# A change to a kernel

A Trainium2 kernel in raw Bass. Each change is traced through the code before it is run; then its result is given, and at the end why.

## The inputs

From the reference program:

~~~python
kernel_name = 'mk_adaln_d2_jaxref_r8_97a993'
~~~

The reference program's inputs, by name, type and shape:

~~~text
L0_attn_seq: float32 [2, 1024, 128]
L0_attn_g_norm: float32 [128]
L0_attn_W_qkv: float32 [128, 3072]
L0_attn_W_out: float32 [1024, 128]
L0_attn_pm: float32 [2, 16, 16, 64]
L0_ffn_gate_w: float32 [64, 128]
L0_ffn_gate_bias: float32 [64]
L0_ffn_Wg: float32 [64, 88, 128]
L0_ffn_Wu: float32 [64, 88, 128]
L0_ffn_Wd: float32 [64, 128, 88]
L0_ffn_Sg: float32 [176, 128]
L0_ffn_Su: float32 [176, 128]
L0_ffn_Sd: float32 [128, 176]
L0_c: float32 [2, 128]
L0_wmod: float32 [128, 768]
L1_attn_norm_w: float32 [128]
L1_attn_op_w: float32 [128, 128]
L1_attn_op_b: float32 [128]
L1_attn_f_in_w: float32 [514, 64]
L1_attn_f_conv_w: float32 [384, 4]
L1_attn_f_conv_b: float32 [384]
L1_attn_f_dt_bias: float32 [2]
L1_attn_f_A_log: float32 [2]
L1_attn_f_D: float32 [2]
L1_attn_f_gnorm_w: float32 [128]
L1_attn_f_outp_w: float32 [64, 128]
L1_attn_b_in_w: float32 [514, 64]
L1_attn_b_conv_w: float32 [384, 4]
L1_attn_b_conv_b: float32 [384]
L1_attn_b_dt_bias: float32 [2]
L1_attn_b_A_log: float32 [2]
L1_attn_b_D: float32 [2]
L1_attn_b_gnorm_w: float32 [128]
L1_attn_b_outp_w: float32 [64, 128]
L1_ffn_w_router: float32 [128, 16]
L1_ffn_b_router: float32 [16]
L1_ffn_w1: float32 [512, 128]
L1_ffn_b1: float32 [512]
L1_ffn_w2: float32 [128, 512]
L1_ffn_b2: float32 [128]
L1_c: float32 [2, 128]
L1_wmod: float32 [128, 768]
~~~

## The kernel

This version passes the check below. Parts that the changes do not touch are left out, as marked.

~~~python
from contextlib import ExitStack
import numpy as np
import concourse.bass as bass
from concourse import mybir
F32 = mybir.dt.float32
F32R = mybir.dt.float32r
BF16 = mybir.dt.bfloat16
ALU = mybir.AluOpType
ACT = mybir.ActivationFunctionType
AX = mybir.AxisListType
P = 128
BATCH, SEQ = 2, 1024
TOK = BATCH * SEQ
TILES = TOK // P
BLK = 512
BLKS = TOK // BLK
# ... lines 17 to 27 left out
NST, HD = 128, 64
# ... lines 29 to 34 left out
def alloc(nc, ctx):
    def sb(name, shape, dt=F32):
        return ctx.enter_context(nc.sbuf_tensor(name, shape, dt))
    def ps(name, shape, dt=F32):
        return ctx.enter_context(nc.psum_tensor(name, shape, dt))
    def sem(name):
        return ctx.enter_context(nc.semaphore(name))
    return sb, ps, sem
def stage_modulation(nc, d, g):
    with ExitStack() as ctx:
        sb, ps, sem = alloc(nc, ctx)
        ct = sb("ct", [P, 2, BATCH])
        st = sb("st", [P, 2, BATCH])
        wmod = sb("wmod", [P, 2, 6 * P])
        mag = sb("mag", [P, 2, 2, BATCH])
        sgn = sb("sgn", [P, 2, 2, BATCH])
        mp = ps("mp", [P, 2, 6, BATCH])
        s_c, s_x, s_silu, s_mod, s_dve = sem("m_c"), sem("m_x"), sem("m_silu"), sem("m_mod"), sem("m_dve")
        block = ctx.enter_context(nc.Block())
        @block.sync
        def _(sp):
            sp.dma_start(ct[:, :, :], d["ct"]).then_inc(s_c, 16)
            sp.dma_start(wmod[:, :, :], d["wmod"]).then_inc(s_c, 16)
            sp.dma_start(g.X[:, :], d["xT"]).then_inc(s_x, 16)
            sp.dma_start(g.ident[:, :], d["ident"]).then_inc(s_x, 16)
            sp.dma_start(g.center[:, :], d["center"]).then_inc(s_x, 16)
            sp.dma_start(g.vecs[:, :], d["vecs"]).then_inc(s_x, 16)
            sp.wait_ge(s_x, 64)
        @block.scalar
        def _(act):
            act.wait_ge(s_c, 32)
            nc.scalar.activation(st[:, :, :], ct[:, :, :], ACT.Silu).then_inc(s_silu, 1)
            act.wait_ge(s_x, 64)
            nc.scalar.activation(g.onesr[:, :], g.ident[:, :], ACT.Identity, scale=0.0, bias=1.0)
        @block.tensor
        def _(pe):
            pe.wait_ge(s_silu, 1)
            for layer in range(2):
                for v in range(6):
                    mm = nc.tensor.matmul(mp[:, layer, v, :], wmod[:, layer, v * P:(v + 1) * P],
                                          st[:, layer, :], start=True, stop=True)
            mm.then_inc(s_mod, 1)
        @block.vector
        def _(dve):
            nc.vector.memset(g.mean_col[:, :], 1.0 / P).then_inc(s_dve, 1)
            nc.vector.memset(g.ones[:, :], 1.0).then_inc(s_dve, 1)
            nc.vector.memset(g.eps[:, 0:1], 1e-5).then_inc(s_dve, 1)
            nc.vector.memset(g.eps[:, 1:2], float(np.finfo(np.float32).eps)).then_inc(s_dve, 1)
            dve.wait_ge(s_mod, 1)
            nc.vector.tensor_copy(g.mod[:, :, :, :], mp[:, :, :, :]).then_inc(s_dve, 1)
            dve.wait_ge(s_dve, 5)
            for n, v in enumerate((1, 4)):
                nc.vector.tensor_scalar(g.mod[:, :, v, :], g.mod[:, :, v, :], 1.0, None, ALU.add).then_inc(s_dve, 1)
            gates = g.mod[:, :, 2:6:3, :]
            nc.vector.tensor_scalar(mag[:, :, :, :], gates, -1.0, None, ALU.mult).then_inc(s_dve, 1)
            nc.vector.tensor_scalar(sgn[:, :, :, :], gates, 0.0, 2.0, ALU.is_ge, ALU.mult).then_inc(s_dve, 1)
            dve.wait_ge(s_dve, 9)
            nc.vector.tensor_tensor(mag[:, :, :, :], mag[:, :, :, :], gates, ALU.max).then_inc(s_dve, 1)
            nc.vector.tensor_scalar(sgn[:, :, :, :], sgn[:, :, :, :], -1.0, None, ALU.add).then_inc(s_dve, 1)
            dve.wait_ge(s_dve, 11)
# ... lines 95 to 101 stand in the diff
        sb, ps, sem = alloc(nc, ctx)
        D, XN, SQ = (sb(tag + n, [P, TOK]) for n in ("D", "XN", "SQ"))
        ST, R = sb(tag + "ST", [P, norms, TILES]), sb(tag + "R", [P, norms, TILES])
        RH, RL = (sb(tag + n, [P, norms, TILES], F32R) for n in ("RH", "RL"))
        DH, DL = (sb(tag + n, [P, 2, BLK], F32R) for n in ("DH", "DL"))
        d_ps, ms_ps, r_ps = (ps(tag + n, [P, 2, BLK]) for n in ("d_ps", "ms_ps", "r_ps"))
        s_cent, s_d, s_sq, s_ms, s_root, s_inv = (sem(tag + n) for n in ("cent", "d", "sq", "ms", "root", "inv"))
        s_r, s_ap, s_h = (sem(tag + n) for n in ("r", "ap", "h"))
        s_dl = sem(tag + "dl")
        s_load = sem(tag + "load") if loads else None
        s_high = sem(tag + "high") if splits else None
        block = ctx.enter_context(nc.Block())
        TB = BLK // P
        RES = BLKS if residual else 0
        ORDER = [(0, b) for b in range(BLKS)]
        if rms:
            ORDER = [(0, 0), (0, 1), (0, 2), (0, 3), (1, 0), (1, 1), (1, 2), (1, 3)]
        def cols(b):
            return slice(b * BLK, (b + 1) * BLK)
        @block.sync
# ... lines 122 to 127 stand in the diff
        def _(pe):
            def mean_square(n, b):
                i = ORDER.index((n, b))
                pe.wait_ge(s_sq, i + 1)
                if i >= 2:
                    pe.wait_ge(s_root, i - 1)
                for t in range(TB):
                    at = slice(b * BLK + t * P, b * BLK + (t + 1) * P)
                    mm = nc.tensor.matmul(ms_ps[:, i % 2, t:t + 1], SQ[:, at], g.mean_col[:, :], start=True, stop=True)
                mm.then_inc(s_ms, 1)
            def broadcast(n, b):
                i = ORDER.index((n, b))
                if i >= 2:
                    pe.wait_ge(s_ap, i - 1)
# ... lines 142 to 145 left out
            for b in range(BLKS):
                if residual:
# ... lines 148 to 160 left out
        def _(act):
            nc.scalar.preload_act_table(ACT.Sqrt)
            def root(n, b):
                i = ORDER.index((n, b))
                act.wait_ge(s_ms, i + 1)
                nc.scalar.activation(ST[:, n, TB * b:TB * (b + 1)], ms_ps[:, i % 2, 0:TB], ACT.Sqrt,
                                     bias=(rms[1] if n else g.eps5)).then_inc(s_root, 1)
            def modulate(b):
                batch = b * BLK // SEQ
                act.wait_ge(s_ap, b + 1)
                nc.scalar.activation(g.H[:, cols(b)], XN[:, cols(b)], ACT.Identity,
                                     scale=g.mod[:, layer, scale, batch:batch + 1],
                                     bias=g.mod[:, layer, shift, batch:batch + 1]).then_inc(s_h, 1)
            done = 0
            for i, (n, b) in enumerate(ORDER):
# ... lines 176 to 186 left out
                if 4 <= i < 4 + len(splits):
                    if i == 4:
                        act.wait_ge(s_load, 16 * len(loads))
                    raw, high, _ = splits[i - 4]
                    nc.scalar.activation(high, raw, ACT.Copy).then_inc(s_high, 1)
            root(*ORDER[-1])
            for b in range(done, BLKS):
                modulate(b)
        @block.gpsimd
        def _(pool):
            for i, (n, b) in enumerate(ORDER):
                pool.wait_ge(s_inv, 4 * i + 3)
                if i >= 2:
                    pool.wait_ge(s_r, i - 1)
                nc.gpsimd.tensor_tensor(DL[:, i % 2, :].rearrange("p (t k) -> p t k", t=TB),
                                        g.ident[:, :].unsqueeze(1).broadcast_to([P, TB, P]),
                                        RL[:, n, TB * b:TB * (b + 1)].unsqueeze(2).broadcast_to([P, TB, P]),
                                        ALU.mult).then_inc(s_dl, 1)
        @block.vector
        def _(dve):
# ... lines 207 to 219 left out
            def apply(n, b):
                i = ORDER.index((n, b))
                dve.wait_ge(s_r, i + 1)
                if n == 0:
                    dve.wait_ge(s_d, RES + b + 1)
                    nc.vector.tensor_tensor(XN[:, cols(b)], D[:, cols(b)], r_ps[:, i % 2, :], ALU.mult).then_inc(s_ap, 1)
                else:
                    dve.wait_ge(s_h, b + 1)
                    nc.vector.scalar_tensor_tensor(out=g.U[:, cols(b)], in0=g.H[:, cols(b)], scalar=rms[0],
                                                   in1=r_ps[:, i % 2, :], op0=ALU.mult, op1=ALU.mult).then_inc(s_ap, 1)
            for i, (n, b) in enumerate(ORDER):
                if n == 0:
                    if residual and b == 0:
                        for c in range(BLKS):
                            batch = c * BLK // SEQ
                            nc.vector.scalar_tensor_tensor(out=g.X[:, cols(c)], in0=g.Y[:, cols(c)],
                                                           scalar=g.mod[:, residual[0], residual[1], batch:batch + 1],
# ... lines 237 to 243 left out
                if 5 <= i < 5 + len(splits):
                    raw, high, low = splits[i - 5]
# ... lines 246 to 251 left out
def attention_loads(d, g, sb):
# ... lines 253 to 260 left out
    loads = [(g.Y[:, :], d["wqk"]), (a.wv[:, :], d["wv"]), (a.wo[:, :, :], d["wo"]),
             (a.pmk[:, :, :], d["pmk"]), (a.maskb[:, :], d["maskb"]), (a.identb[:, :], d["identb"])]
    for par in range(2):
        for seg in range(SEGS):
            loads.append((a.V[SEG:KEYS, par, seg, :], d["pmv"]))
    wqk = g.Y[:, :].rearrange("p (a b) -> p a b", b=P)
    halves = [slice(0, PAIRS), slice(PAIRS, 2 * PAIRS)]
    splits = [(a.wv[:, :], a.wvh[:, :], a.wvl[:, :])] + [(wqk[:, h, :], a.wqkh[:, h, :], a.wqkl[:, h, :]) for h in halves]
    return a, loads, splits
def stage_attention(nc, d, g, a):
    with ExitStack() as ctx:
        sb, ps, sem = alloc(nc, ctx)
# ... lines 273 to 290 left out
        s_pm, s_gh, s_gl, s_cs = (sem("a_" + n) for n in ("pm", "gh", "gl", "cs"))
        s_qk, s_rot, s_sin, s_add = (sem("a_" + n) for n in ("qk", "rot", "sin", "add"))
        s_v, s_vev = sem("a_v"), sem("a_vev")
        s_sc, s_mx, s_nm, s_exp, s_sum, s_rc, s_pr = (sem("a_" + n) for n in ("sc", "mx", "nm", "exp", "sum", "rc", "pr"))
        s_tr, s_ptev, s_av, s_oev, s_y, s_yev = (sem("a_" + n) for n in ("tr", "ptev", "av", "oev", "y", "yev"))
# ... lines 296 to 308 left out
        block = ctx.enter_context(nc.Block())
        @block.sync
        def _(sp):
            def load(n, par):
                src = d["cs"][bass.ds(n, 1), :, :].rearrange("o p n -> (o p) n")
                if not (isinstance(n, int) and n < 1):
                    sp.wait_ge(s_add, (n - 1) * ROPES + 1)
                sp.dma_start(cs[:, par, :, :].rearrange("p a b -> p (a b)"), src).then_inc(s_cs, 16)
            def first():
                load(0, 0)
            def body(it, par, which):
                if which != "last":
                    load(it + 1, 1 - par)
            loops(sp, body, first, noop)
        @block.tensor
        def _(pe):
# ... lines 325 to 370 left out
            def project_v(n, par, v):
# ... lines 372 to 376 left out
                nc.tensor.matmul(v_bank[:, :], Gh[:, par, toks], wvl[:, cols], start=False, stop=True).then_inc(s_v, 1)
# ... lines 378 to 425 left out
        def _(dve):
            def low_block(n, par):
                dve.wait_ge(s_gh, n + 1)
                if not (isinstance(n, int) and n < 2):
                    dve.wait_ge(s_v, (n - 1) * (VH // 2))
# ... lines 431 to 450 left out
            def softmax_b(it, u):
                U = it * UNITS + u
                dve.wait_ge(s_exp, U + 1)
                nc.vector.tensor_reduce(SM[:, u % 2, :], PR[:, u % 4, :, :], AX.X, ALU.add).then_inc(s_sum, 1)
                dve.wait_ge(s_sum, U + 1)
# ... lines 456 to 511 left out
        def _(act):
# ... lines 513 to 527 left out
            def take_v(n, par, v):
                act.wait_ge(s_v, n * (VH // 2) + v + 1)
# ... lines 530 to 543 left out
            def high_block(n, par):
                if not (isinstance(n, int) and n < 2):
                    act.wait_ge(s_v, (n - 1) * (VH // 2))
# ... lines 547 to 578 left out
def stage_route(nc, d, g, r, e):
    with ExitStack() as ctx:
        sb, ps, sem = alloc(nc, ctx)
# ... lines 582 to 590 left out
        SP = sb("SP", [P, TILES, 2, EXPERTS])
        lg = ps("lg", [P, 2, TILES // 2, EXPERTS])
        rt = ps("rt", [P, 2, 4, P])
        s_lg, s_sig, s_v, s_tr, s_ev, s_hh = (sem("r_" + n) for n in ("lg", "sig", "v", "tr", "ev", "hh"))
        block = ctx.enter_context(nc.Block())
        @block.sync
        def _(sp):
            for k in range(RING):
                sp.dma_start(e.W[:, k, :, :].rearrange("p a b -> p (a b)"), d["w4"][k]).then_inc(e.s_ld[k], 16)
        @block.tensor
        def _(pe):
            for t in range(TILES):
                mm = nc.tensor.matmul(lg[:, t // 8, t % 8, :], g.H[:, t * P:(t + 1) * P], gate[:, :], start=True, stop=True)
                if t % 8 == 7:
                    mm.then_inc(s_lg, 1)
            pe.wait_ge(s_v, ROUTE_STEPS)
            for q in range(TILES // 4):
                if q >= 2:
                    pe.wait_ge(s_ev, q - 1)
                for t in range(4):
                    mm = nc.tensor.transpose(rt[:, q % 2, t, :], SP[:, 4 * q + t, :, :], g.ident[:, :])
                mm.then_inc(s_tr, 1)
        @block.gpsimd
        def _(pool):
            for b in range(BLKS):
                cols = slice(b * BLK, (b + 1) * BLK)
                pool.wait_ge(s_hh, b + 1)
                nc.gpsimd.tensor_tensor(g.Hl[:, cols], g.H[:, cols], g.Hh[:, cols], ALU.subtract)
            for n in range(AHEAD):
                pool.wait_ge(e.s_wh, n + 1)
                nc.gpsimd.tensor_tensor(e.WL[:, n, :, :], e.W[:, n, 0:3, :], e.WH[:, n, 0:3, :], ALU.subtract).then_inc(e.s_wl, 1)
        @block.scalar
        def _(act):
            nc.scalar.preload_act_table(ACT.Sigmoid)
            for h in range(2):
                act.wait_ge(s_lg, h + 1)
                nc.scalar.activation(SC[:, 8 * h:8 * h + 8, :], lg[:, h, :, :], ACT.Sigmoid).then_inc(s_sig, 1)
            for b in range(BLKS):
                cols = slice(b * BLK, (b + 1) * BLK)
                nc.scalar.activation(g.Hh[:, cols], g.H[:, cols], ACT.Copy).then_inc(s_hh, 1)
            for n in range(AHEAD):
                act.wait_ge(e.s_ld[n], 16)
                nc.scalar.activation(e.WH[:, n, :, :], e.W[:, n, :, :], ACT.Copy).then_inc(e.s_wh, 1)
            for q in range(TILES // 4):
                act.wait_ge(s_tr, q + 1)
                nc.scalar.activation(g.RT[:, q * BLK:(q + 1) * BLK].rearrange("p (t k) -> p t k", t=4),
                                     rt[:, q % 2, :, :], ACT.Copy).then_inc(s_ev, 1)
        @block.vector
        def _(dve):
            n = 0
            def step(ins, wait=True):
                nonlocal n
                ins.then_inc(s_v, 1)
                n += 1
                if wait:
                    dve.wait_ge(s_v, n)
# ... lines 647 to 689 left out
def stage_experts(nc, d, g, e):
# ... lines 691 to 694 left out
    with ExitStack() as ctx:
        sb, ps, sem = alloc(nc, ctx)
        W, WH, WL = e.W, e.WH, e.WL
        zero = sb("zero", [P, BLK], BF16)
        SG, TT = (sb(n, [P, 2, BLK]) for n in ("SG", "TT"))
        HH = sb("HH", [P, 4, BLK])
        HHh, HHl = (sb(n, [P, 4, BLK], F32R) for n in ("HHh", "HHl"))
        g_ps, u_ps, rb_ps, acc = (ps(n, [P, 2, BLK]) for n in ("g_ps", "u_ps", "rb_ps", "acc"))
        s_ld, s_wh, s_wl = e.s_ld, e.s_wh, e.s_wl
        s_z, s_g, s_u, s_rb, s_silu, s_t, s_hh, s_hi, s_lo, s_down, s_out = (
            sem("e_" + n) for n in ("z", "g", "u", "rb", "silu", "t", "hh", "hi", "lo", "down", "out"))
        def runs(eng, body):
            for half in range(2):
                n0 = half * CHUNKS
                def one(i, k):
                    body(half, i * RING + (n0 + k), (n0 + k) % RING, i + (n0 + k) // RING,
# ... lines 711 to 718 left out
        def cols(half, tb):
            return slice((half * TBS + tb) * BLK, (half * TBS + tb + 1) * BLK)
# ... lines 721 to 724 left out
        block = ctx.enter_context(nc.Block())
        @block.sync
        def _(sp):
            def body(half, n, k, uses, c):
                if early(n, RING):
                    return
                sp.wait_ge(s_wl, n - (RING - 1))
                sp.dma_start(W[:, k, :, :].rearrange("p a b -> p (a b)"),
                             d["w4"][bass.ds(n - half * CHUNKS, 1), :, :].rearrange("o p n -> (o p) n")).then_inc(s_ld[k], 16)
            runs(sp, body)
        @block.gpsimd
        def _(pool):
            def body(half, n, k, uses, c):
                if early(n, AHEAD):
                    return
                pool.wait_ge(s_wh, n + 1)
                nc.gpsimd.tensor_tensor(WL[:, k, :, :], W[:, k, 0:3, :], WH[:, k, 0:3, :], ALU.subtract).then_inc(s_wl, 1)
            runs(pool, body)
        @block.tensor
        def _(pe):
# ... lines 745 to 752 left out
            def open_sums(half):
                if half == 0:
# ... lines 755 to 759 left out
            def body(half, n, k, uses, c):
                for tb in range(TBS):
# ... lines 762 to 765 left out
                    hi, lo = g.Hh[:, cols(half, tb)], g.Hl[:, cols(half, tb)]
# ... lines 767 to 772 left out
                    if not shared(c):
                        if not early(U, 2):
                            pe.wait_ge(s_hh, U - 1)
                        nc.tensor.matmul(rb_ps[:, tb, :], WH[:, k, 3, :], g.RT[:, cols(half, tb)],
                                         start=True, stop=True).then_inc(s_rb, 1)
                    if c == 1 and tb == 0:
                        open_sums(half)
# ... lines 780 to 785 left out
        def _(act):
# ... lines 787 to 797 left out
            def take_sums(half):
                act.wait_ge(s_down, (half + 1) * CHUNKS * TBS)
                for tb in range(TBS):
                    nc.scalar.activation(g.Y[:, cols(half, tb)], acc[:, tb, :], ACT.Copy).then_inc(s_out, 1)
            def body(half, n, k, uses, c):
                for tb in range(TBS):
# ... lines 804 to 812 left out
                    if tb == 0 and c == 1 and half == 1:
# ... lines 814 to 818 left out
        def _(dve):
            nc.vector.memset(zero[:, :], 0.0).then_inc(s_z, 1)
            def low(U, j):
                dve.wait_ge(s_hi, U + 1)
                if not early(U, 4):
                    dve.wait_ge(s_down, U - 3)
                nc.vector.tensor_tensor(HHl[:, j, :], HH[:, j, :], HHh[:, j, :], ALU.subtract).then_inc(s_lo, 1)
            def body(half, n, k, uses, c):
                for tb in range(TBS):
                    U, j = n * TBS + tb, (2 * k + tb) % 4
                    dve.wait_ge(s_silu, U + 1)
                    dve.wait_ge(s_u, U + 1)
                    nc.vector.tensor_tensor(TT[:, tb, :], SG[:, tb, :], u_ps[:, tb, :], ALU.mult).then_inc(s_t, 1)
                    if not early(U, 1):
                        low(U - 1, (j - 1) % 4)
                    dve.wait_ge(s_t, U + 1)
                    if shared(c):
                        nc.vector.tensor_copy(HH[:, j, :], TT[:, tb, :]).then_inc(s_hh, 1)
                    else:
                        dve.wait_ge(s_rb, U + 1 - half * SHARED_UNITS)
                        nc.vector.tensor_tensor(HH[:, j, :], TT[:, tb, :], rb_ps[:, tb, :], ALU.mult).then_inc(s_hh, 1)
            runs(dve, body)
            low(ALL * TBS - 1, 3)
def stage_moe(nc, d, g, r):
    with ExitStack() as ctx:
        sb, _, _ = alloc(nc, ctx)
        g.RT = sb("RT", [P, TOK], F32R)
        g.Hh, g.Hl = sb("Hh", [P, TOK], F32R), sb("Hl", [P, TOK], F32R)
        _, _, sem = alloc(nc, ctx)
        e = Shared()
        e.W = sb("W", [P, RING, 4, P])
        e.WH, e.WL = sb("WH", [P, RING, 4, P], F32R), sb("WL", [P, RING, 3, P], F32R)
        e.s_ld = [sem(f"e_ld{k}") for k in range(RING)]
        e.s_wh, e.s_wl = sem("e_wh"), sem("e_wl")
        stage_route(nc, d, g, r, e)
# ... lines 854 to 874 stand in the diff
        A = sb("A", [P, 4])
        shape = [P, TILES, 4]
        VV, NV, E, W1, DD, IZ, LN = (sb(n, shape) for n in ("VV", "NV", "E", "W1", "DD", "IZ", "LN"))
        job_ps = ps("job_ps", [P, 4, BLK])
# ... lines 879 to 886 stand in the diff
        block = ctx.enter_context(nc.Block())
        def blocks(eng, body):
            with eng.Fori(0, BATCH) as b:
# ... lines 890 to 904 stand in the diff
            nc.gpsimd.memset(U2[HD:P, 0, :, 0:4], 0.0).then_inc(s_pad, 1)
            nc.gpsimd.memset(U2[0:HD, 1, :, SEQ:W2], 0.0).then_inc(s_pad, 1)
            nc.gpsimd.memset(U2[HD:P, 1, :, SEQ - 1:W2], 0.0).then_inc(s_pad, 1)
            pool.wait_ge(s_pad, 4)
            nc.gpsimd.memset(U2[:, 0, :, 3 + SEQ:W2], 0.0).then_inc(s_pad, 1)
        @block.tensor
        def _(pe):
            for t in range(TILES):
# ... lines 913 to 921 stand in the diff
                pairs = 2 if c < 3 else 1
                for q in range(pairs):
                    wh, wl = ((wch[:, dr, q, c * P:(c + 1) * P], wcl[:, dr, q, c * P:(c + 1) * P]) if c < 3 else
                              (m.wzh[:, dr, :], m.wzl[:, dr, :]))
                    at = bass.ds(b * W2 + h * BLK + (base + q * FAR[dr]), BLK)
                    nc.tensor.matmul(job_ps[:, j % 4, :], wh, high[:, at], start=(q == 0), stop=False)
                    nc.tensor.matmul(job_ps[:, j % 4, :], wh, low[:, at], start=False, stop=False)
                    mm = nc.tensor.matmul(job_ps[:, j % 4, :], wl, high[:, at], start=False, stop=(q == pairs - 1))
                mm.then_inc(s_job, 1)
            blocks(pe, job)
            pe.wait_ge(s_v, PROJECT_STEPS)
            for k in range(2):
                for dr in range(DIRS):
                    nc.tensor.matmul(sum_ps[:, k, 2 * dr:2 * dr + 2, :], m.tri[:, 2 * dr + k, :],
                                     m.AA[:, :, 2 * dr:2 * dr + 2].rearrange("p t h -> p h t"), start=True, stop=True)
            nc.tensor.matmul(sum_ps[:, 2, :, :], g.ones[:, :], m.AA[:, :, :].rearrange("p t h -> p h t"),
                             start=True, stop=True).then_inc(s_sum, 1)
        @block.scalar
        def _(act):
            act.sem_inc(s_ev, 4)
# ... lines 942 to 950 stand in the diff
            nc.scalar.activation(E[:, :, :], NV[:, :, :], ACT.Exp).then_inc(s_act, 1)
            act.wait_ge(s_v, 4)
            nc.scalar.activation(LN[:, :, :], W1[:, :, :], ACT.Ln).then_inc(s_act, 1)
            nc.scalar.preload_act_table(ACT.Silu)
            def job(b, h, j, J):
                dr, c = j // 4, j % 4
                act.wait_ge(s_job, J + 1)
                at = bass.ds(b * SEQ + h * BLK, BLK)
                if c < 3:
                    nc.scalar.activation(m.XBC[:, dr, c, at], job_ps[:, j % 4, :], ACT.Silu, bias=cb[:, dr, c:c + 1]).then_inc(s_ev, 1)
                else:
                    nc.scalar.activation(m.SZ[:, dr, at], job_ps[:, j % 4, :], ACT.Silu).then_inc(s_ev, 1)
            blocks(act, job)
            act.wait_ge(s_sum, 1)
            nc.scalar.activation(m.EX[:, :, :, :], sum_ps[:, :, :, :], ACT.Exp).then_inc(s_act, 1)
        @block.vector
        def _(dve):
            n = 0
            def step(ins):
                nonlocal n
                ins.then_inc(s_v, 1)
                n += 1
                dve.wait_ge(s_v, n)
            for dr in range(DIRS):
                mm = nc.vector.tensor_tensor(wc[:, dr, :, :], cw[:, dr, :, :],
                                             wx[:, dr, :].unsqueeze(1).broadcast_to([P, 2, 3 * P]), ALU.mult)
# ... lines 977 to 985 stand in the diff
            step(nc.vector.tensor_scalar(NV[:, :, :], VV[:, :, :], -1.0, None, ALU.mult))
            step(nc.vector.tensor_tensor(NV[:, :, :], NV[:, :, :], VV[:, :, :], ALU.min))
            dve.wait_ge(s_act, 2)
            step(nc.vector.tensor_scalar(W1[:, :, :], E[:, :, :], 1.0, None, ALU.add))
            step(nc.vector.tensor_scalar(DD[:, :, :], W1[:, :, :], -1.0, None, ALU.add))
            step(nc.vector.tensor_scalar(IZ[:, :, :], DD[:, :, :], 0.0, None, ALU.is_equal))
            step(nc.vector.tensor_tensor(DD[:, :, :], DD[:, :, :], IZ[:, :, :], ALU.add))
            step(nc.vector.reciprocal(DD[:, :, :], DD[:, :, :]))
            dve.wait_ge(s_act, 3)
# ... lines 995 to 1003 left out
def stage_mamba_scan(nc, g, m):
    SEQS, STEPS = DIRS * BATCH, SEQ // P
    with ExitStack() as ctx:
        sb, ps, sem = alloc(nc, ctx)
# ... lines 1008 to 1013 left out
        DX, DS = sb("DX", [P, 2, 2, HD]), sb("DS", [P, 2, 2, HD])
        YT = sb("YT", [P, 2, 2, HD])
        HST, HD1 = sb("HST", [P, SEQS, 2, HD]), sb("HD1", [P, 2, 2, HD])
# ... lines 1017 to 1020 left out
        (s_z, s_cp, s_ar, s_t, s_d, s_ed, s_bt, s_gm, s_dx, s_ds, s_mt, s_y, s_y1, s_y2, s_h1, s_h2, s_yt, s_yev) = (
            sem("s_" + n) for n in ("z", "cp", "ar", "t", "d", "ed", "bt", "gm", "dx", "ds", "mt", "y", "y1", "y2", "h1",
                                    "h2", "yt", "yev"))
        block = ctx.enter_context(nc.Block())
        def early(U, n=2):
            return isinstance(U, int) and U < n
        def tile(i, q):
            dr, b = q // BATCH, q % BATCH
            return i + b * STEPS if dr == 0 else i * -1 + (b * STEPS + STEPS - 1)
# ... lines 1030 to 1043 left out
        def heads(i, q, kind):
            dr = q // BATCH
            return m.EX[:, kind, 2 * dr:2 * dr + 2, bass.ds(tile(i, q), 1)].broadcast_to([P, 2, HD])
        LAST = (STEPS - 1, SEQS - 1)
        @block.scalar
        def _(act):
            nc.scalar.preload_act_table(ACT.Exp)
            def copy(i, q, U):
                if not early(U, SEQS):
                    act.wait_ge(s_y, U - (SEQS - 1))
                nc.scalar.activation(CP[:, q, :, :], m.XBC[:, q // BATCH, :, at(i, q)], ACT.Copy).then_inc(s_cp, 1)
# ... lines 1055 to 1066 left out
            def take_y(i, q, U):
                act.wait_ge(s_yt, U + 1)
                nc.scalar.activation(m.YB[:, q // BATCH, at(i, q)], yt_ps[:, q % 2, 0, :], ACT.Copy).then_inc(s_yev, 1)
# ... lines 1070 to 1075 left out
        def _(pool):
            def decays(i, q, U):
                dr = q // BATCH
                if not early(U):
                    pool.wait_ge(s_d, U - 1)
                shape = [P, 2, P]
                nc.gpsimd.tensor_tensor(AR[:, q % 2, :, :], m.tri[:, 2 * dr, :].unsqueeze(1).broadcast_to(shape),
                                        m.AA[:, bass.ds(tile(i, q), 1), 2 * dr:2 * dr + 2].rearrange("p o h -> p h o")
                                        .broadcast_to(shape), ALU.mult).then_inc(s_ar, 1)
            def body(i, q, U):
                if early(U, 1):
                    decays(i, q, U)
                decays(*ahead(i, q), U + 1)
                pool.wait_ge(s_dx, U + 1)
                if not early(U):
                    pool.wait_ge(s_y, U - 1)
                nc.gpsimd.tensor_tensor(DS[:, q % 2, :, :], DX[:, q % 2, :, :], heads(i, q, 1), ALU.mult).then_inc(s_ds, 1)
                if early(U, SEQS):
                    pool.wait_ge(s_z, 1)
                if not early(U):
                    pool.wait_ge(s_h2, U - 1)
                nc.gpsimd.tensor_tensor(HD1[:, q % 2, :, :], HST[:, q, :, :], heads(i, q, 2), ALU.mult).then_inc(s_h1, 1)
            units(pool, body, lambda: None)
        @block.tensor
        def _(pe):
            def phase1(i, q, U):
                dr, k = q // BATCH, q % 2
# ... lines 1103 to 1110 left out
                nc.tensor.matmul(d_ps[:, k, 0:2, :], m.tri[:, 2 * dr + 1, :], AR[:, k, :, :], start=True, stop=True)
                nc.tensor.transpose(d_ps[:, k, 2, :], CP[:, q, 1, :], g.ident[:, :]).then_inc(s_d, 1)
            def phase2(i, q, U):
# ... lines 1114 to 1121 left out
                for h in range(2):
                    nc.tensor.matmul(y_ps[:, k, 0, h * HD:(h + 1) * HD], MT[:, k, h, :], DX[:, k, h, :], start=True, stop=True)
# ... lines 1124 to 1145 left out
        def _(dve):
            nc.vector.memset(HST[:, :, :, :], 0.0).then_inc(s_z, 1)
            def body(i, q, U):
                dr, k = q // BATCH, q % 2
                dve.wait_ge(s_t, U + 1)
                nc.vector.tensor_tensor(GM[:, k, :], t_ps[:, k, 1, :], m.tri[:, 2 * dr, :], ALU.mult).then_inc(s_gm, 1)
# ... lines 1152 to 1154 left out
                nc.vector.tensor_tensor(DX[:, k, :, :], t_ps[:, k, 0, :].rearrange("p (h c) -> p h c", h=2),
                                        m.DT[:, bass.ds(tile(i, q), 1), 2 * dr:2 * dr + 2].rearrange("p o h -> p h o")
                                        .broadcast_to([P, 2, HD]), ALU.mult).then_inc(s_dx, 1)
# ... lines 1158 to 1177 left out
def stage_mamba_output(nc, g, m):
    with ExitStack() as ctx:
        sb, ps, sem = alloc(nc, ctx)
        wp, op = m.wp, m.op
        YG = sb("YG", [P, DIRS, TOK])
        SQ = sb("oSQ", [P, 2, BLK])
        CAT = sb("CAT", [P, 2, BLK])
        ms_ps, r_ps = ps("oms", [P, 2, BLK]), ps("or", [P, 2, BLK])
        cat_ps, o_ps = ps("cat_ps", [P, 2, BLK]), ps("oo_ps", [P, 2, BLK])
        s_dl = sem("o_dl")
        s_g1, s_g2, s_sq, s_ms, s_st, s_r, s_b, s_yn, s_cat, s_cc, s_o, s_out = (
            sem("o_" + n) for n in ("g1", "g2", "sq", "ms", "st", "r", "b", "yn", "cat", "cc", "o", "out"))
        ITEMS = DIRS * BLKS
        TB = BLK // P
# ... lines 1192 to 1195 left out
        def cols(n):
            return slice((n // 2) * BLK, (n // 2 + 1) * BLK)
        def steps(*jobs):
            for i in range(ITEMS + 6):
                for job, lag in jobs:
                    if 0 <= i - lag < ITEMS:
                        job(i - lag)
        block = ctx.enter_context(nc.Block())
        @block.tensor
        def _(pe):
# ... lines 1206 to 1220 left out
            def project(n):
                blk, dr = n // 2, n % 2
                pe.wait_ge(s_yn, n + 1)
                if blk >= 2 and dr == 0:
                    pe.wait_ge(s_cc, blk - 1)
                nc.tensor.matmul(cat_ps[dr * HD:(dr + 1) * HD, blk % 2, :], wp[:, dr, :], YG[:, dr, cols(n)],
# ... lines 1227 to 1236 left out
        def _(act):
            nc.scalar.preload_act_table(ACT.Sqrt)
            def square(n):
                act.wait_ge(s_g2, n + 1)
                if n >= 2:
                    act.wait_ge(s_ms, n - 1)
                nc.scalar.activation(SQ[:, n % 2, :], YG[:, n % 2, cols(n)], ACT.Square).then_inc(s_sq, 1)
            def root(n):
                act.wait_ge(s_ms, n + 1)
                nc.scalar.activation(ST[:, n, :], ms_ps[:, n % 2, 0:TB], ACT.Sqrt, bias=g.eps5).then_inc(s_st, 1)
            def take_cat(n):
                blk = n // 2
                if n % 2:
                    act.wait_ge(s_cat, n + 1)
                    if blk >= 2:
                        act.wait_ge(s_o, blk - 1)
                    nc.scalar.activation(CAT[:, blk % 2, :], cat_ps[:, blk % 2, :], ACT.Copy).then_inc(s_cc, 1)
            steps((square, 0), (root, 1), (take_cat, 3))
        @block.gpsimd
        def _(pool):
            def gate(n):
                dr = n % 2
                pool.wait_ge(s_g1, n + 1)
                nc.gpsimd.tensor_tensor(YG[:, dr, cols(n)], YG[:, dr, cols(n)], m.SZ[:, dr, cols(n)], ALU.mult).then_inc(s_g2, 1)
            def diagonal(n):
                pool.wait_ge(s_r, 4 * n + 3)
                if n >= 2:
                    pool.wait_ge(s_b, n - 1)
                nc.gpsimd.tensor_tensor(DL[:, n % 2, :, :], g.ident[:, :].unsqueeze(1).broadcast_to([P, TB, P]),
                                        RL[:, n, :].unsqueeze(2).broadcast_to([P, TB, P]), ALU.mult).then_inc(s_dl, 1)
            steps((gate, 0), (diagonal, 2))
        @block.vector
        def _(dve):
            def skip(n):
                dr = n % 2
                nc.vector.scalar_tensor_tensor(out=YG[:, dr, cols(n)], in0=m.XBC[:, dr, 0, cols(n)], scalar=DS[dr],
                                               in1=m.YB[:, dr, cols(n)], op0=ALU.mult, op1=ALU.add).then_inc(s_g1, 1)
# ... lines 1274 to 1297 left out
def stage_mamba(nc, g, m):
    with ExitStack() as ctx:
        sb, _, _ = alloc(nc, ctx)
        m.XBC, m.SZ = sb("XBC", [P, DIRS, 3, TOK]), sb("SZ", [P, DIRS, TOK])
        m.DT, m.AA, m.EX = sb("DT", [P, TILES, 4]), sb("AA", [P, TILES, 4]), sb("EX", [P, 3, 4, TILES])
        stage_mamba_project(nc, g, m)
        with ExitStack() as inner:
            m.YB = inner.enter_context(nc.sbuf_tensor("YB", [P, DIRS, TOK], F32))
# ... lines 1306 to 1314 left out
def stage_ffn(nc, g, f, out):
    CH = HID1 // P
    with ExitStack() as ctx:
        sb, ps, sem = alloc(nc, ctx)
# ... lines 1319 to 1327 left out
        h_ps, mb_ps, y_ps = ps("fh", [P, 2, BLK]), ps("fmb", [P, 2, BLK]), ps("fy", [P, 2, BLK])
        s_lg, s_v, s_exp, s_mt, s_mev, s_h, s_hr, s_mb, s_hm, s_y, s_yb, s_x, s_out = (
            sem("f_" + n) for n in ("lg", "v", "exp", "mt", "mev", "h", "hr", "mb", "hm", "y", "yb", "x", "out"))
        JOBS = BLKS * CH
        def cols(b):
            return slice(b * BLK, (b + 1) * BLK)
        block = ctx.enter_context(nc.Block())
        @block.sync
        def _(sp):
            for b in range(BLKS):
                sp.wait_ge(s_x, b + 1)
                sp.dma_start(out[:, cols(b)], g.X[:, cols(b)]).then_inc(s_out, 16)
            sp.wait_ge(s_out, 16 * BLKS)
        @block.tensor
        def _(pe):
# ... lines 1343 to 1351 left out
            pe.wait_ge(s_v, FFN_STEPS)
            for half in range(2):
                if half:
                    pe.wait_ge(s_mev, 1)
                for t in range(8):
                    mm = nc.tensor.transpose(mt_ps[:, t, :], MK[:, 8 * half + t, :], identb[:, :])
# ... lines 1358 to 1375 left out
        def _(act):
            nc.scalar.preload_act_table(ACT.Exp)
            for J in range(JOBS):
                if J == 4:
                    act.wait_ge(s_v, 4)
                    nc.scalar.activation(V[:, :, :], V[:, :, :], ACT.Exp).then_inc(s_exp, 1)
                act.wait_ge(s_h, J + 1)
                nc.scalar.activation(HR[:, J % CH, cols(J // CH)], h_ps[:, J % 2, :], ACT.Relu,
                                     bias=b1[:, J % CH:J % CH + 1]).then_inc(s_hr, 1)
            for half in range(2):
                act.wait_ge(s_mt, half + 1)
                nc.scalar.activation(MKT[:, half * SEQ:(half + 1) * SEQ].rearrange("e (t k) -> e t k", t=8),
                                     mt_ps[:, :, :], ACT.Copy).then_inc(s_mev, 1)
            for b in range(BLKS):
                act.wait_ge(s_y, b + 1)
                nc.scalar.activation(g.Y[:, cols(b)], y_ps[:, b % 2, :], ACT.Identity, bias=g.vec["b2"]).then_inc(s_yb, 1)
        @block.vector
        def _(dve):
            n = 0
            def step(ins, wait=True):
                nonlocal n
                ins.then_inc(s_v, 1)
                n += 1
                if wait:
                    dve.wait_ge(s_v, n)
# ... lines 1401 to 1424 left out
            for b in range(BLKS):
                batch = b * BLK // SEQ
# ... lines 1427 to 1432 left out
def program(nc, d, out):
    with ExitStack() as ctx:
        sb, _, _ = alloc(nc, ctx)
        g = Shared()
        g.X, g.H, g.U, g.Y = (sb(n, [P, TOK]) for n in ("X", "H", "U", "Y"))
        g.mod, g.vecs = sb("mod", [P, 2, 6, BATCH]), sb("vecs", [P, len(VECS)])
# ... lines 1439 to 1442 left out
        g.vec = {n: g.vecs[:, i:i + 1] for i, n in enumerate(VECS)}
        stage_modulation(nc, d, g)
        with ExitStack() as scope:
            a, loads, splits = attention_loads(d, g, alloc(nc, scope)[0])
            stage_norm(nc, g, "n0", 0, 0, rms=(g.vec["g_norm"], g.eps_machine), loads=loads, splits=splits)
            stage_attention(nc, d, g, a)
        with ExitStack() as scope:
            r, loads = route_loads(d, alloc(nc, scope)[0])
# ... lines 1451 to 1459 stand in the diff
            stage_norm(nc, g, "n3", 1, 1, residual=(1, 2), loads=loads)
            stage_ffn(nc, g, f, out)
def constants():
    def bits(a):
        return np.ascontiguousarray((np.ascontiguousarray(a, np.float32).view(np.uint32) >> 16).astype(np.uint16))
    inv = (1.0 / np.float32(10000.0) ** (np.arange(0, DH, 2, dtype=np.float32) / np.float32(DH))).astype(np.float32)
    ang = np.repeat(np.arange(SEQ, dtype=np.float32)[:, None] * inv, 2, axis=-1)
    sign = np.where(np.arange(DH) % 2 == 0, np.float32(-1), np.float32(1))
    cs = np.stack([np.cos(ang), np.sin(ang) * sign])
    cs = np.tile(cs.transpose(2, 1, 0), (2, BATCH, 1))
# ... lines 1470 to 1484 left out
def layouts(x, sel):
# ... lines 1486 to 1490 left out
    L["vecs"] = np.stack([a["L0_attn_g_norm"], a["L1_attn_norm_w"], a["L1_attn_op_b"], a["L1_ffn_b2"],
                          a["L1_attn_f_gnorm_w"], a["L1_attn_b_gnorm_w"],
                          np.repeat(a["L1_attn_f_D"], HD), np.repeat(a["L1_attn_b_D"], HD)], 1)
# ... lines 1494 to 1512 left out
    L["wz"] = np.stack([np.concatenate([m[:, 0:P], np.zeros((HD, P), m.dtype)]) for m in inw], 1)
    wdt = np.zeros((P, 4), np.float32)
    wdt[0:HD, 0:2], wdt[HD:P, 2:4] = inw[0][:, 4 * P:], inw[1][:, 4 * P:]
    L["wdt"] = wdt
    cw = [a[f"L1_attn_{k}_conv_w"].T for k in dirs]
    L["cw"] = np.stack([np.stack([np.repeat(m[[3 - 2 * q, 2 - 2 * q]], HD, axis=0) for q in range(2)], 1) for m in cw], 1)
# ... lines 1519 to 1529 left out
def kernel(**inputs):
# ... lines 1531 to 1541 left out
    return np.ascontiguousarray(r.results[0]["out_xT"].T).reshape(BATCH, SEQ, P)
~~~

## The check

Each version is built for the chip and then run in the instruction-level simulator with its race detector on. The run must end, and the outputs must be finite and agree with the reference within bounds. A version can fail by a data race, a semaphore race, a deadlock, NaN or inf, wrong values, a read of memory that it has not written, or a refusal by the build. The simulator fills memory that was never written with NaN and refuses most reads of bytes that still belong to an earlier tile. The race detector takes semaphore waits and drains, with what follows from them, as order. Queue order serves between TensorE's matmuls and transposes, except in the row-tile case below; on another engine it does not order a compute instruction's write after an earlier compute instruction's read, whatever the distance. It also counts as data races, when nothing orders them, two engines on one PSUM bank and 32-partition quadrant, reads included; two matmuls from different row tiles of one tiling mode into one bank and quadrant; and two Pool instructions in which different Q7 cores both read or both write the same 16 partitions, the cores being counted from each operand's start partition. A wait on an engine's compute instruction covers its earlier compute instructions. Most reads of SBUF or PSUM bytes last written under another tensor's name are refused, padding included.

## Change 1, to the kernel above

~~~diff
--- before.py
+++ after.py
@@ -95,7 +95,7 @@
             nc.vector.tensor_scalar(mag[:, :, :, :], mag[:, :, :, :], 0.25, None, ALU.max).then_inc(s_dve, 1)
             dve.wait_ge(s_dve, 12)
             nc.vector.tensor_tensor(gates, mag[:, :, :, :], sgn[:, :, :, :], ALU.mult).then_inc(s_dve, 1)
-def stage_norm(nc, g, tag, layer, half, rms=None, residual=None, loads=(), splits=()):
+def stage_norm(nc, g, tag, layer, half, rms=None, residual=None, loads=(), splits=(), copies=()):
     norms = 2 if rms else 1
     scale, shift = (1, 0) if half == 0 else (4, 3)
     with ExitStack() as ctx:
@@ -122,6 +122,9 @@
         def _(sp):
             for dst, src in loads:
                 sp.dma_start(dst, src).then_inc(s_load, 16)
+            for blocks, dst, src, s_copied in copies:
+                sp.wait_ge(s_ap, BLKS + blocks)
+                sp.dma_start(dst, src).then_inc(s_copied, 16)
             if loads:
                 sp.wait_ge(s_load, 16 * len(loads))
         @block.tensor
@@ -854,21 +857,31 @@
         stage_experts(nc, d, g, e)
 W2 = SEQ + CONVPAD
 DIRS = 2
-def mamba_loads(d, sb):
+def mamba_loads(d, g, sb, sem):
     m = Shared()
     m.wx, m.cw = sb("wx", [P, DIRS, 3 * P]), sb("cw", [P, DIRS, 2, 3 * P])
     m.wz, m.wdt = sb("wz", [P, DIRS, P]), sb("wdt", [P, 4])
     m.wzh, m.wzl = (sb(n, [P, DIRS, P], F32R) for n in ("wzh", "wzl"))
     m.cb, m.dtb, m.al = sb("cb", [P, DIRS, 3]), sb("dtb", [P, 4]), sb("al", [P, 4])
     m.tri, m.wp, m.op = sb("tri", [P, 4, P]), sb("wp", [P, DIRS, HD]), sb("op", [P, P])
+    m.U2l = sb("U2l", [P, DIRS, BATCH, W2], F32R)
+    m.U2 = m.U2l[:, :, :, :].bitcast(F32)
+    m.s_u2 = [sem(f"m_u2{b}") for b in range(BATCH)]
+    m.copies = []
+    for b in range(BATCH):
+        t0, blocks = b * SEQ, (b + 1) * SEQ // BLK
+        m.copies += [(blocks, m.U2[0:HD, 0, b, 3:3 + SEQ], g.U[0:HD, t0:t0 + SEQ], m.s_u2[b]),
+                     (blocks, m.U2[HD:P, 0, b, 4:3 + SEQ], g.U[0:HD, t0:t0 + SEQ - 1], m.s_u2[b]),
+                     (blocks, m.U2[0:HD, 1, b, 0:SEQ], g.U[HD:P, t0:t0 + SEQ], m.s_u2[b]),
+                     (blocks, m.U2[HD:P, 1, b, 0:SEQ - 1], g.U[HD:P, t0 + 1:t0 + SEQ], m.s_u2[b])]
     return m, [(m.wx[:, :, :], d["wxbc"]), (m.cw[:, :, :, :], d["cw"]), (m.wz[:, :, :], d["wz"]), (m.wdt[:, :], d["wdt"]),
                (m.cb[:, :, :], d["cb"]), (m.dtb[:, :], d["dtb"]), (m.al[:, :], d["alog"]), (m.tri[:, :, :], d["tri"]),
                (m.wp[:, :, :], d["wp"]), (m.op[:, :], d["opT"])]
 def stage_mamba_project(nc, g, m):
     with ExitStack() as ctx:
         sb, ps, sem = alloc(nc, ctx)
-        U2h, U2l = (sb(n, [P, DIRS, BATCH, W2], F32R) for n in ("U2h", "U2l"))
-        U2 = U2l[:, :, :, :].bitcast(F32)
+        U2h = sb("U2h", [P, DIRS, BATCH, W2], F32R)
+        U2, U2l = m.U2, m.U2l
         wch, wcl = (sb(n, [P, DIRS, 2, 3 * P], F32R) for n in ("wch", "wcl"))
         wc = sb("wc", [P, DIRS, 2, 3 * P])
         wx, cw, wdt, cb, dtb, al = m.wx, m.cw, m.wdt, m.cb, m.dtb, m.al
@@ -879,8 +892,8 @@
         dt_ps = ps("dt_ps", shape)
         sum_ps = ps("sum_ps", [P, 3, 4, TILES])
         s_u2h, s_u2l, s_wch, s_wcl = (sem("p_" + n) for n in ("u2h", "u2l", "wch", "wcl"))
-        s_u2, s_pad, s_wc, s_dt, s_v, s_act, s_job, s_ev, s_sum = (
-            sem("p_" + n) for n in ("u2", "pad", "wc", "dt", "v", "act", "job", "ev", "sum"))
+        s_pad, s_wc, s_dt, s_v, s_act, s_job, s_ev, s_sum = (
+            sem("p_" + n) for n in ("pad", "wc", "dt", "v", "act", "job", "ev", "sum"))
         JOBS = 4 * DIRS
         SHIFT = (3, 0)
         FAR = (-2, 2)
@@ -890,15 +903,6 @@
                 with eng.Fori(0, SEQ // BLK) as h:
                     for j in range(JOBS):
                         body(b, h, j, (b * (SEQ // BLK) + h) * JOBS + j)
-        @block.sync
-        def _(sp):
-            for b in range(BATCH):
-                t0 = b * SEQ
-                for dst, src in ((U2[0:HD, 0, b, 3:3 + SEQ], g.U[0:HD, t0:t0 + SEQ]),
-                                 (U2[HD:P, 0, b, 4:3 + SEQ], g.U[0:HD, t0:t0 + SEQ - 1]),
-                                 (U2[0:HD, 1, b, 0:SEQ], g.U[HD:P, t0:t0 + SEQ]),
-                                 (U2[HD:P, 1, b, 0:SEQ - 1], g.U[HD:P, t0 + 1:t0 + SEQ])):
-                    sp.dma_start(dst, src).then_inc(s_u2, 16)
         @block.gpsimd
         def _(pool):
             nc.gpsimd.memset(U2[0:HD, 0, :, 0:3], 0.0).then_inc(s_pad, 1)
@@ -913,9 +917,10 @@
                 mm = nc.tensor.matmul(dt_ps[:, t, :], g.U[:, t * P:(t + 1) * P], wdt[:, :], start=True, stop=True)
             mm.then_inc(s_dt, 1)
             pe.wait_ge(s_wcl, 1)
-            pe.wait_ge(s_u2l, DIRS * BATCH)
             def job(b, h, j, J):
                 dr, c = j // 4, j % 4
+                if j == 0:
+                    pe.wait_ge(s_u2l, b * DIRS + DIRS)
                 pe.wait_ge(s_ev, J + 1)
                 base = dr * BATCH * W2 + SHIFT[dr]
                 high, low = (t[:, :, :, :].rearrange("p a b c -> p (a b c)") for t in (U2h, U2l))
@@ -942,9 +947,9 @@
             act.wait_ge(s_wc, 1)
             nc.scalar.activation(wch[:, :, :, :], wc[:, :, :, :], ACT.Copy).then_inc(s_wch, 1)
             act.wait_ge(s_pad, 5)
-            act.wait_ge(s_u2, 128)
-            for dr in range(DIRS):
-                for b in range(BATCH):
+            for b in range(BATCH):
+                act.wait_ge(m.s_u2[b], 64)
+                for dr in range(DIRS):
                     nc.scalar.activation(U2h[:, dr, b, :], U2[:, dr, b, :], ACT.Copy).then_inc(s_u2h, 1)
             nc.scalar.activation(A[:, :], al[:, :], ACT.Exp).then_inc(s_act, 1)
             act.wait_ge(s_v, 3)
@@ -977,9 +982,9 @@
             mm.then_inc(s_wc, 1)
             dve.wait_ge(s_wch, 1)
             nc.vector.tensor_tensor(wcl[:, :, :, :], wc[:, :, :, :], wch[:, :, :, :], ALU.subtract).then_inc(s_wcl, 1)
-            for dr in range(DIRS):
-                for b in range(BATCH):
-                    dve.wait_ge(s_u2h, dr * BATCH + b + 1)
+            for b in range(BATCH):
+                for dr in range(DIRS):
+                    dve.wait_ge(s_u2h, b * DIRS + dr + 1)
                     nc.vector.tensor_tensor(U2l[:, dr, b, :], U2[:, dr, b, :], U2h[:, dr, b, :], ALU.subtract).then_inc(s_u2l, 1)
             dve.wait_ge(s_dt, 1)
             step(nc.vector.tensor_tensor(VV[:, :, :], dt_ps[:, :, :], dtb[:, :].unsqueeze(1).broadcast_to(shape), ALU.add))
@@ -1451,9 +1456,10 @@
             stage_norm(nc, g, "n1", 0, 1, residual=(0, 2), loads=loads)
             stage_moe(nc, d, g, r)
         with ExitStack() as scope:
-            m, loads = mamba_loads(d, alloc(nc, scope)[0])
+            sb, _, sem = alloc(nc, scope)
+            m, loads = mamba_loads(d, g, sb, sem)
             stage_norm(nc, g, "n2", 1, 0, rms=(g.vec["norm_w"], g.eps5), residual=(0, 5), loads=loads,
-                       splits=[(m.wz[:, :, :], m.wzh[:, :, :], m.wzl[:, :, :])])
+                       splits=[(m.wz[:, :, :], m.wzh[:, :, :], m.wzl[:, :, :])], copies=m.copies)
             stage_mamba(nc, g, m)
         with ExitStack() as scope:
             f, loads = ffn_loads(d, alloc(nc, scope)[0])
~~~

### Trace

1. Hunks in order.
 - `stage_norm` gains a parameter `copies=()`.
 - Its sync body waits on `s_ap`, then issues DMAs that increment `s_copied`, between the loads and the final `s_load` wait.
 - `mamba_loads` takes `g, sb, sem`. It allocates `U2l` (F32R, [P, 2, 2, W2]), its F32 view `m.U2`, two semaphores `m_u20` and `m_u21`, and eight copy tuples.
 - `stage_mamba_project` keeps only `U2h` local.
 - Semaphore `p_u2` goes.
 - The sync block of that stage goes.
 - PE's `s_u2l` wait moves into `job` at `j == 0`, with value `b * DIRS + DIRS`.
 - ACT waits per batch on `m.s_u2[b]` for 64 and runs b outside dr.
 - DVE takes the same order, with thresholds `b * DIRS + dr + 1`.
 - `program` passes `sb`, `sem` and `copies`.

2. Does the `s_ap` threshold cover `g.U`? With `rms`, ORDER is (0,0)..(0,3),(1,0)..(1,3). `apply` increments `s_ap` once in either branch, and its wait `dve.wait_ge(s_r, i + 1)` numbers it by i. `modulate(b)` waiting for `s_ap` b+1 agrees that the first four are n=0. For b=0, `blocks` = 1*1024//512 = 2, so the wait is 6: (1,0) and (1,1) are complete, which is `g.U` columns 0:1024. For b=1, `blocks` = 4, so the wait is 8, with every column written. The calls of `apply` are in lines left out (237 to 243 and 246 to 251); the printed waits agree with this order but do not fix it.

3. Source ranges. b=0 reads 0:1024, 0:1023 and 1:1024. b=1 reads 1024:2048, 1024:2047 and 1025:2048. While the b=0 copies run, DVE writes columns 1024:1536 and 1536:2048 for (1,2) and (1,3). Those are disjoint, so no write meets the read.

4. Could SP's new waits make a cycle? SP issues all ten loads first, so ACT's `act.wait_ge(s_load, 16 * len(loads))` at i == 4 is met by DMAs already issued. `s_ap` comes from DVE, whose printed waits are on `s_r`, `s_d` and `s_h`, none of them fed by SP after the loads. SP passes 6, then 8, then its `s_load` wait. For the other norm stages `copies` is empty, so nothing is added there. In n0, whose `apply` is alike, the tuple is empty as well.

5. Completion of the copies. Each batch has four DMAs of 16 on its own semaphore, 64 in all. ACT waits for exactly 64, so no partial sum of one batch can be filled by the other batch's DMAs. The Trainium skill's DMA page warns of just that mixing when DMAs share a semaphore, and says only the full count means landed. Here the wait is the full total. Nothing in n2 waits for them, so they may still be in flight when the block ends. The first reader of `U2` is ACT, behind `act.wait_ge(m.s_u2[b], 64)`. DVE's subtract reads and overwrites it behind `s_u2h`, so it inherits that order.

6. What lies in the `U2l` bytes before? The tensor is allocated in `scope` before `stage_norm`, after `stage_moe` has left its own block and stack. The copies are written under the name U2l, and `.bitcast(F32)` is a view of that tensor. The stack keeps it until after `stage_mamba`, so no other tensor takes those bytes while a copy is in flight.

7. Are pads and data complete and apart? Direction 0, lower half: memset 0:3, data 3:1027, memset 1027:W2. Upper half: memset 0:4, data 4:1027, tail memset. Direction 1, lower: data 0:1024, memset 1024:W2. Upper: data 0:1023, memset 1023:W2. The Pool memsets may now run beside late copies or after them, but no element is in both sets. ACT has `act.wait_ge(s_pad, 5)` before any read, and its conversion of the full row then finds every element written.

8. New order of splitting. ACT: s_u2h = 1 for (b0,dr0), 2 for (b0,dr1), 3 for (b1,dr0), 4 for (b1,dr1). DVE waits for `b * DIRS + dr + 1` = 1, 2, 3, 4 over the same pairs. Had the old `dr * BATCH + b + 1` stayed, b0,dr1 would have waited for 3; the new formula matches. `s_u2l` reaches 2 after both directions of batch 0 and 4 after batch 1.

9. PE jobs. At b=0, j=0 PE waits for 2; h=1 repeats 2; at b=1 it waits for 4, twice. Jobs j=1..7 follow on the same queue. Do batch-0 jobs touch only batch-0 rows? dr=0: base 3, q=1 gives 1; at h=1 the last index is 512+3+511 = 1026. W2 must be at least 1027, since data is written up to 3+SEQ. dr=1: base 2*W2, q=1 adds 2, last offset 1025. All stay inside row (dr, b), so batch 1's halves, perhaps still being rewritten by DVE, are not read. With b=1 the start is W2 later, covered by 4. The value is an expression on the loop register, as `J + 1` is in the neighbouring wait.

10. Does earlier PE work clash in PSUM? `job_ps` is four full 2 KiB banks. `dt_ps` is 256 bytes and `sum_ps` 768 bytes, so they cannot lie in those four. DVE's read of `dt_ps` beside batch-0 matmuls touches another bank. PE can issue four jobs on the initial `s_ev` of 4, then needs ACT. ACT reaches its job loop through `s_pad`, `s_u2` and `s_v` waits; DVE's `s_v` steps need `s_u2h` and `s_dt`, and `s_dt` precedes the jobs on PE. No cycle closes.

11. Leftovers. `s_u2` no longer has a printed user in project; `U2, U2l = m.U2, m.U2l` supplies the remaining names. The tuple variable `blocks` in `sp` shadows nothing used there. `alloc` returns `sb, ps, sem`, so the unpacking is right, and `m_u20` and `m_u21` differ from the modulation names.

12. Space, since `U2l` (about 16 KiB) now lives through scan and output. Output stage: X, H, U, Y 32 KiB; mamba loads about 15; U2l 16; XBC and SZ 64; YB 16; YG 16; SQ and CAT 8; diagonals and small ones perhaps 15. That is near 182 KiB against about 208. In n2: 32 + 15 + 16 + 24 + 8 and small, about 100. In project the sum is unchanged. Some declarations are left out, but the margin is tens of KiB.

13. The DMAs are F32 to F32 between SBUF slices, issued from SP, with partitions in dim 0 and a contiguous last dim: no cast and no PSUM. Later writes of `g.U`, wherever they are, come after the project stage, in which ACT has consumed all 128 counts.

14. Weighing: no fault found. The riskiest access is the early copy reading `g.U` during n2, closed by `sp.wait_ge(s_ap, BLKS + blocks)`. Next is PE's early read of batch 0, closed by the wait for 2 together with the row bound 1026. What remains open is the unseen calls of `apply` and how a block's end treats a DMA in flight. The forecast is that the version passes.

Verdict before the run: it passes the check (chance of passing: 89 in 100).

### Result

The version passed the check.

## Why change 1 passed

A near version failed with a semaphore race:

~~~text
SemaphoreRace: Activation (I-5778) waits for semaphore $174 m_u2 >= 64, which can be met by SP (I-5307) (incremented it to 16), SP (I-5309) (incremented it to 32), SP (I-5311) (incremented it to 48), SP (I-5313) (incremented it to 64) and also by SP (I-5315) (incremented it to 80), SP (I-5317) (incremented it to 96), SP (I-5319) (incremented it to 112), SP (I-5321) (incremented it to 128): on hardware the wait may pass after either.
~~~

From that version to this one (the hunks that bear on the fault; 2 others are left out):

~~~diff
--- before.py
+++ after.py
@@ -123,7 +123,7 @@
             for dst, src in loads:
                 sp.dma_start(dst, src).then_inc(s_load, 16)
-            for blocks, dst, src in copies:
+            for blocks, dst, src, s_copied in copies:
                 sp.wait_ge(s_ap, BLKS + blocks)
-                sp.dma_start(dst, src).then_inc(s_copy, 16)
+                sp.dma_start(dst, src).then_inc(s_copied, 16)
             if loads:
                 sp.wait_ge(s_load, 16 * len(loads))
@@ -867,12 +867,12 @@
     m.U2l = sb("U2l", [P, DIRS, BATCH, W2], F32R)
     m.U2 = m.U2l[:, :, :, :].bitcast(F32)
-    m.s_u2 = sem("m_u2")
+    m.s_u2 = [sem(f"m_u2{b}") for b in range(BATCH)]
     m.copies = []
     for b in range(BATCH):
         t0, blocks = b * SEQ, (b + 1) * SEQ // BLK
-        m.copies += [(blocks, m.U2[0:HD, 0, b, 3:3 + SEQ], g.U[0:HD, t0:t0 + SEQ]),
-                     (blocks, m.U2[HD:P, 0, b, 4:3 + SEQ], g.U[0:HD, t0:t0 + SEQ - 1]),
-                     (blocks, m.U2[0:HD, 1, b, 0:SEQ], g.U[HD:P, t0:t0 + SEQ]),
-                     (blocks, m.U2[HD:P, 1, b, 0:SEQ - 1], g.U[HD:P, t0 + 1:t0 + SEQ])]
+        m.copies += [(blocks, m.U2[0:HD, 0, b, 3:3 + SEQ], g.U[0:HD, t0:t0 + SEQ], m.s_u2[b]),
+                     (blocks, m.U2[HD:P, 0, b, 4:3 + SEQ], g.U[0:HD, t0:t0 + SEQ - 1], m.s_u2[b]),
+                     (blocks, m.U2[0:HD, 1, b, 0:SEQ], g.U[HD:P, t0:t0 + SEQ], m.s_u2[b]),
+                     (blocks, m.U2[HD:P, 1, b, 0:SEQ - 1], g.U[HD:P, t0 + 1:t0 + SEQ], m.s_u2[b])]
     return m, [(m.wx[:, :, :], d["wxbc"]), (m.cw[:, :, :, :], d["cw"]), (m.wz[:, :, :], d["wz"]), (m.wdt[:, :], d["wdt"]),
                (m.cb[:, :, :], d["cb"]), (m.dtb[:, :], d["dtb"]), (m.al[:, :], d["alog"]), (m.tri[:, :, :], d["tri"]),
@@ -949,5 +949,5 @@
             act.wait_ge(s_pad, 5)
             for b in range(BATCH):
-                act.wait_ge(m.s_u2, (b + 1) * 64)
+                act.wait_ge(m.s_u2[b], 64)
                 for dr in range(DIRS):
                     nc.scalar.activation(U2h[:, dr, b, :], U2[:, dr, b, :], ACT.Copy).then_inc(s_u2h, 1)
~~~

The change starts the `U2` copies inside the n2 norm and lets ACT convert batch 0 before batch 1's copies have landed. The easiest place to break is ACT's read of `U2[:, dr, b, :]`. It is kept right by `act.wait_ge(m.s_u2[b], 64)` on `m.s_u2 = [sem(f"m_u2{b}") for b in range(BATCH)]`: each semaphore receives four copies of 16, so 64 is its full total.

The near version had one `m_u2` and waited for `(b + 1) * 64`. Its message shows the wait for 64 met by I-5307 to I-5313, likely batch 0's copies, and also by I-5315 to I-5319 and I-5321, likely batch 1's. SP waits only for `s_ap` between issues, not for earlier copies, so all eight can be in flight. The rule is in the message and in the Trainium skill's DMA page: engines finish independently, so increments of a later DMA can fill the count while an earlier one is still landing. With one semaphore for both batches, ACT could convert batch 0 while some of its rows were stale.

The source side is kept by `sp.wait_ge(s_ap, BLKS + blocks)`: 6 means `g.U` columns 0 to 1023 are written, 8 means all 2048. PE is kept by `pe.wait_ge(s_u2l, b * DIRS + DIRS)`, which is 2, then 4.

On a chip. No chip run of this version is shown, and a pass in the simulator leaves that open.

The trace in hindsight. The forecast was right. Step 5 decided it: it counts four DMAs of 16 per semaphore and names the mixing that the near version's message reports. Steps 2, 3, 8 and 9 close the other risks, and their numbers recount: 6 and 8; 1, 2, 3, 4; last indices 1026 and 1025.



Step 2 rests in part on left-out calls of `apply`, step 12 on left-out declarations, and step 13 on unseen writes of `g.U`. The pass settles, for the simulator, the two doubts left open in step 14: the calls of `apply`, and copies still in flight when the n2 block ends.

To carry over. When one wait for a group of DMAs is split so that a reader starts after the first part, check that no DMA of a later part increments the same semaphore while the first part is in flight; each part waited on needs its full total, and its own semaphore unless the later part's increments are ordered after that wait or after the increments it counts.
